# A change to a kernel

A Trainium2 kernel in raw Bass. Each change is traced through the code before it is run; then its result is given, and at the end why.

## The inputs

From the reference program:

~~~python
kernel_name = 'mk_gnn_preln_d4_gnn_r16_819a9d'
~~~

The reference program's inputs, by name, type and shape:

~~~text
x: float32 [6250, 96]
src: int32 [100000]
dst: int32 [100000]
edge_attr_32: float32 [100000, 32]
edge_type_8: int32 [100000]
L0_gnn_We: float32 [32, 96]
L0_gnn_be: float32 [96]
L0_gnn_W1: float32 [96, 96]
L0_gnn_b1: float32 [96]
L0_gnn_W2: float32 [96, 96]
L0_gnn_b2: float32 [96]
L0_gnn_gamma: float32 [96]
L0_gnn_beta: float32 [96]
L1_gnn_t_emb: float32 [1, 384]
L1_gnn_W1: float32 [96, 96]
L1_gnn_b1: float32 [96]
L1_gnn_W2: float32 [96, 96]
L1_gnn_b2: float32 [96]
L1_gnn_We: float32 [384, 96]
L1_gnn_be: float32 [96]
L2_gnn_weights: float32 [2, 8, 8, 12, 12]
L2_gnn_loop_w: float32 [2, 96, 96]
L2_gnn_bias: float32 [2, 96]
~~~

## The kernel

This version passes the check below. Parts that the changes do not touch are left out, as marked.

~~~python
import concourse.bass as bass
from concourse import mybir
from contextlib import ExitStack
F32, I32 = mybir.dt.float32, mybir.dt.int32
F16, F8, U8 = mybir.dt.float16, mybir.dt.float8e4, mybir.dt.uint8
ALU, ACT = mybir.AluOpType, mybir.ActivationFunctionType
X = mybir.AxisListType.X
P = 128
N, D, E = 6250, 96, 100000
NB = -(-N // P)
LAST = N - (NB - 1) * P
W = NB * D
ED = 32
RELS, BASES = 8, 8
SUB = D // BASES
T_DIM = 384
STEPS = 10
ALPHA, BETA = 0.1, 0.9
THETA = BETA ** STEPS + ALPHA * sum(BETA ** i for i in range(STEPS))
EC = E // P
ER = E - EC * P
ECP = EC + 1
CH = 71
NCH = EC // CH
assert NCH * CH == EC and NCH % 2 == 1
MC = 11
MCH = EC // MC
RING_S = 4
assert MCH * MC == EC and MCH % RING_S == RING_S - 1
GT = 8
SLOTS = 4
T = 832
assert T >= E // P + NB and T % (GT * SLOTS) == 0
ROUNDS = T // (GT * SLOTS)
PADT = GT
GROUPS = T // GT
RW = 4 + D
RS = D + 1
SW = 2
BANK = 512
CB = BANK // D
NQ = -(-NB // CB)
NT = -(-NB // 4)
CONSTS = 8
ZEROS = 20
WEIGHTS = 4 + 2 * (BASES + 2) + 4 + 4 + 4 + 2
SB = 7
SG = NB // SB
assert SG * SB == NB and SG == 7
GC = SB * P
PG = 2
HALF = GC // 2
PC = PG * GC
RING = 4
MOST = 16
ZS = 64.0
class Count:
    def __init__(self, sem):
        self.sem, self.value, self.kept = sem, 0, []
    def step(self, instruction):
        instruction.then_inc(self.sem, 1)
        self.value = self.value + 1
    def enter(self, i, per):
        self.kept.append((self.value, per))
        self.value = self.value + i * per
        self.at = self.value
    def leave(self, trips):
        before, per = self.kept.pop()
        self.value = before + per * trips
def build(nc, x, src, dst, edge_attr_32, edge_type_8, L0_gnn_We, L0_gnn_be, L0_gnn_W1, L0_gnn_b1,
# ... lines 71 to 73 left out
    with ctx:
        ctx.enter_context(nc.allow_non_contiguous_dma("small weights, transposed on the way"))
        def sb(name, shape, dt=F32):
            return ctx.enter_context(nc.sbuf_tensor(name, shape, dt))
        def sem(name):
            return ctx.enter_context(nc.semaphore(name))
        rec_dst = nc.dram_tensor("rec_dst", (P * T, RW), I32).ap()
        rec_src = nc.dram_tensor("rec_src", (P * T, SW), I32).ap()
        table = nc.dram_tensor("node_table", (P * NB, D), F32).ap()
        table_rel = nc.dram_tensor("relation_table", (P * NB * RELS, D), F32).ap()
        table_rows = table.rearrange("(p b) f -> p (b f)", p=P)
        table_rel_rows = table_rel.rearrange("(p b r) f -> p b (r f)", p=P, b=NB)
        counts = nc.dram_tensor("edge_counts", (SG, P, NB * GC), U8).ap()
# ... lines 87 to 90 left out
        acc = sb("edge_sums", [P, W])
# ... lines 92 to 99 left out
        tiles_dst = sb("block_of_tile_dst", [1, T + 2 * PADT], I32)
# ... lines 101 to 104 left out
        def work(k, dt=F32):
            whole, k = (tab, k) if k < 6 else (hT_whole, k)
            lo = k * ECP if k < 6 else RING_S * MC * ED + (k - 6) * ECP
            v = whole[:, lo:lo + ECP]
            return v.bitcast(dt) if dt != F32 else v
# ... lines 110 to 115 left out
        rows = sb("rows", [P, SLOTS, GT, RS])
        flat = rows[:, :, :, :].rearrange("p s t w -> p (s t w)")
        low, high = flat[:, 0:ECP].bitcast(I32), flat[:, ECP:2 * ECP].bitcast(I32)
        onehot = sb("onehot", [P, 2, GT * P])
        idx_st = sb("staged_rows", [P, SLOTS, GT], I32)
        rec_in = sb("records_in", [P, SLOTS, GT, RW], I32)
        STAGE = 4736
# ... lines 123 to 130 left out
        def bytes_of(a, lo, n, dt):
            size = 2 if dt == F16 else 1 if dt == F8 else 4
            return a[:, lo // 4:(lo + n * size) // 4].bitcast(dt) if dt != F32 else a[:, lo // 4:lo // 4 + n]
# ... lines 134 to 141 left out
        col_no = bytes_of(stage_f, rel_bytes, PC, F16)
        assert rel_bytes + PC * 2 <= STAGE * 4 and RING_S * MC * RW <= STAGE
        over = sb("over_16", [P, NB * 4])
        slot_bytes = SB * GC
# ... lines 146 to 153 left out
        before = sb("before", [P, P])
        upto = sb("upto", [NB, NB])
        places = sb("places", [P, GT * P])
        tile_no = flat[0:NB, 2 * ECP:2 * ECP + T]
        tile_ge = rec_in[0:NB, :, :, :].rearrange("p s t w -> p (s t w)")[:, 0:T].bitcast(F32)
        we_diag = sb("We_diag", [P, 4 * D])
        w1a = sb("L0_W1", [D, D])
# ... lines 161 to 173 left out
        we1 = sb("L1_We", [P, 3, D])
        t_row = sb("t_row", [P, D])
        t_sig = sb("t_sig", [P, D])
        cnt = sb("cnt", [P, NB])
        tot = sb("tot", [P, NB])
        tot_i = sb("tot_i", [P, NB], I32)
        ends = sb("ends", [P, NB])
        start = sb("start", [P, NB])
        totT = sb("totT", [NB, 1])
        totT_i = sb("totT_i", [NB, 1], I32)
        endT = sb("endT", [NB, 1])
        deg = {"dst": sb("deg_dst", [P, NB]), "src": sb("deg_src", [P, NB])}
        factors = sb("node_factors", [P, 3, NB])
        dinv, w_row, w_col = factors[:, 0, :], factors[:, 1, :], factors[:, 2, :]
        norm2 = sb("node_norm", [P, NB])
        stats = sb("stats", [P, NB, 6])
        mv = sb("mean_var", [P, NB, 2])
        rstd = sb("rstd", [P, NB])
        bstats = sb("bstats", [D, NT, 6])
        bmv = sb("bmv", [D, 2])
        bcol = sb("bcol", [D, 4])
        hist_room = onehot[:, :, :].rearrange("p s w -> p (s w)").bitcast(mybir.dt.bfloat16)
        oh_loc = hist_room[:, 0:2 * MC * P].rearrange("p (s c n) -> p s c n", s=2, c=MC)
        oh_blk = hist_room[:, 2 * MC * P:2 * MC * (P + NB)].rearrange("p (s c b) -> p s c b", s=2, c=MC)
        blk_no = flat[:, 2 * ECP + T:2 * ECP + T + MC * NB]
        place_no = sb("place_no", [P, P], F16)
        minus = sb("minus_16", [P, 1])
        most = sb("most", [P, 1])
        flag = sb("flag", [1, 1], I32)
        f1 = sb("L3_factor", [P, NB])
        f2 = sb("L3_last_factor", [P, NB])
        banks = [ctx.enter_context(nc.psum_tensor(f"bank{i}", [P, BANK], F32)) for i in range(8)]
        wide = banks[0:4]
        tbank, pbank, part = banks[0:2], banks[2:4], banks[4:8]
        summed = banks[7][:, 0:D]
        summed_and_count = banks[7][:, 0:RS]
        edge_T, edge_out = banks[6], (banks[4], banks[5], banks[3])
        consts = sem("consts")
        edges_in = sem("edges_in")
        x_in = sem("x_in")
        weights_in = sem("weights_in")
        memset_done = sem("memset_done")
        rec_zero = sem("rec_zero")
        dve_step = sem("dve_step")
        cnt_ready = sem("cnt_ready")
        tot_ready = sem("tot_ready")
        tilesT_ready = sem("tilesT_ready")
        endT_ready = sem("endT_ready")
        ge_ready = sem("ge_ready")
        off_ready = sem("off_ready")
        pos_ready = sem("pos_ready")
        sort_read = sem("sort_read")
        ea_arrived = [sem(f"ea_arrived{i}") for i in range(RING_S)]
        ea_read = sem("ea_read")
        ea_kept = sem("ea_kept")
        ea_out = sem("ea_out")
        ea_used = sem("ea_used")
        staged = sem("staged")
        scattered = [sem(f"scattered{i}") for i in range(RING_S)]
        edges_again = sem("edges_again")
        sums_zero = sem("sums_zero")
        s_staged = sem("s_staged")
        s_scattered = [sem(f"s_scattered{i}") for i in range(2)]
        last_staged = sem("last_staged")
        last_scattered = sem("last_scattered")
        by_src_in = sem("by_src_in")
        hist_ready = sem("hist_ready")
        hist_used = sem("hist_used")
        hist_out = sem("hist_out")
        idx_in = [sem(f"idx_in{i}") for i in range(SLOTS)]
        col_no_made = sem("col_no_made")
        kept = sem("kept")
        packed = sem("packed")
        checked = sem("checked")
        tiles_known = sem("tiles_known")
        oh_ready = sem("count_onehot_ready")
        oh_free = sem("count_onehot_free")
        act_begun = sem("act_begun")
        dve_begun = sem("dve_begun")
        counts_out = [sem(f"counts_out{i}") for i in range(4)]
        most_ready = sem("most_ready")
        most_ps = sem("most_ps")
        flag_ready = sem("flag_ready")
        counts_in = [sem(f"counts_in{i}") for i in range(SG)]
        slot_free = sem("slot_free")
        bank_done = sem("bank_done")
        bank_free = sem("bank_free")
        sums_used = sem("sums_used")
        z_ready = sem("z_ready")
        pe_begun = sem("pe_begun")
        sp_begun = sem("sp_begun")
        general_step = sem("general_step")
        dense_step = sem("dense_step")
        rec_arrived = [sem(f"rec_arrived{i}") for i in range(SLOTS)]
        rec_free = sem("rec_free")
        gathered = [sem(f"gathered{i}") for i in range(SLOTS)]
        onehot_ready = sem("onehot_ready")
        rows_free = sem("rows_free")
        pre_ready = sem("pre_ready")
        msg_ready = sem("msg_ready")
        pool_begun = sem("pool_begun")
        table_ready = sem("table_ready")
        table_out = sem("table_out")
        std_in = sem("std_in")
        std_out = sem("std_out")
        hT_in = [sem(f"hT_in{i}") for i in range(5)]
        hT_ps = [sem(f"hT_ps{i}") for i in range(5)]
        hT_sb = [sem(f"hT_sb{i}") for i in range(5)]
        mlp_ps = sem("mlp_ps")
        mlp_hid = sem("mlp_hid")
        mlp_ps2 = sem("mlp_ps2")
        mlp_out = sem("mlp_out")
        bn_in = sem("bn_in")
        bn_std = sem("bn_std")
        bn_ready = sem("bn_ready")
        bn_out = sem("bn_out")
        back_ps = sem("back_ps")
        back_used = sem("back_used")
        proj_ps = [sem(f"proj_ps{i}") for i in range(4)]
        proj_used = [sem(f"proj_used{i}") for i in range(4)]
        rel_ps = [sem(f"rel_ps{i}") for i in range(2)]
        rel_a = [sem(f"rel_a{i}") for i in range(2)]
        rel_b = [sem(f"rel_b{i}") for i in range(2)]
        rel_out = [[sem(f"rel_out{i}_{j}") for j in range(2)] for i in range(2)]
        t_ps = sem("t_ps")
        root_in = sem("root_in")
        root_out = sem("root_out")
        t_pre = sem("t_pre")
        t_act = sem("t_act")
        silu_in = sem("silu_in")
        silu_out = sem("silu_out")
        y_ready = sem("y_ready")
        y_out = sem("y_out")
        def blocks(a, q=None, n=CB):
            v = a[:, :].rearrange("p (b f) -> p b f", f=D)
            return v if q is None else v[:, q * n:min(NB, (q + 1) * n), :]
        def by_node(s, lo=0, hi=NB):
            return s[:, lo:hi].unsqueeze(2).broadcast_to([P, hi - lo, D])
        def by_feature(r, n):
            return r.unsqueeze(1).broadcast_to([P, n, D])
        def blocks_of(eng, tiles, t0):
            def load(at, n, most):
                return nc.values_load_multi_w_load_instructions(
                    tiles[0:1, bass.ds(t0 + at, n)], engines=(eng.engine,), min_val=0, max_val=most,
                    skip_runtime_bounds_check_because="the blocks are clamped to the last one when they are made")[1]
            return load(PADT - 1, 1, NB) + load(PADT, GT, NB - 1), load(PADT + GT, 1, NB)
        FIRST = {"L0": 0, "L1a": ROUNDS, "L1b": 2 * ROUNDS, "L2a": 3 * ROUNDS, "L2b": 4 * ROUNDS}
        L3_FIRST = 5 * ROUNDS
        block = ctx.enter_context(nc.Block())
        @block.sync
        def _(sp):
            for name, a in (("dst", dst), ("src", src), ("type", edge_type_8)):
                sp.dma_start(ints[name][:, 0:EC], a[0:EC * P].rearrange("(p c) -> p c", p=P)).then_inc(edges_in, 16)
                sp.dma_start(ints[name][0:ER, EC:ECP], a[EC * P:E].rearrange("(p c) -> p c", c=1)).then_inc(edges_in, 16)
            sp.wait_ge(memset_done, 1)
            sp.dma_start(blocks(xs)[:, 0:NB - 1, :], x[0:(NB - 1) * P, :].rearrange("(b p) f -> p b f", p=P)).then_inc(x_in, 16)
            sp.dma_start(blocks(xs)[0:LAST, NB - 1, :], x[(NB - 1) * P:N, :]).then_inc(x_in, 16)
            ea_cols = edge_attr_32[0:EC * P, :].rearrange("(p c) f -> p (c f)", p=P)
            def load_ea(slot, at, read):
                if read is not None:
                    sp.wait_ge(ea_read, read)
                sp.dma_start(ea_in[:, slot, :], ea_cols[:, bass.ds(at, MC * ED)]).then_inc(ea_arrived[slot], 16)
# ... lines 336 to 339 left out
            for l in range(2):
                for b in range(BASES):
                    to = rw[l][b * SUB:(b + 1) * SUB, :].rearrange("i (r c) -> i r c", r=RELS)[:, :, b * SUB:(b + 1) * SUB]
                    sp.dma_start(to, L2_gnn_weights[l, :, b, :, :].rearrange("r i o -> i r o")).then_inc(weights_in, 16)
                sp.dma_start(lw[l][:, :], L2_gnn_loop_w[l, :, :]).then_inc(weights_in, 16)
                sp.dma_start(bias2[:, l, :], L2_gnn_bias[l:l + 1, :].broadcast_to([P, D])).then_inc(weights_in, 16)
            for to, a in ((w1a, L0_gnn_W1), (w2a, L0_gnn_W2), (w1b, L1_gnn_W1), (w2b, L1_gnn_W2)):
                sp.dma_start(to[:, :], a).then_inc(weights_in, 16)
            for j, a in enumerate((L0_gnn_b1, L0_gnn_b2, L0_gnn_gamma, L0_gnn_beta)):
                sp.dma_start(cols[:, j:j + 1], a.rearrange("(p c) -> p c", c=1)).then_inc(weights_in, 16)
            for to, a in ((be_row, L0_gnn_be), (b1_row, L1_gnn_b1), (b2_row, L1_gnn_b2), (be1_row, L1_gnn_be)):
                sp.dma_start(to[:, :], a.rearrange("(a f) -> a f", a=1).broadcast_to([P, D])).then_inc(weights_in, 16)
            sp.dma_start(we1[:, :, :], L1_gnn_We.rearrange("(c p) f -> p c f", p=P)).then_inc(weights_in, 16)
            sp.dma_start(t_col[:, :], L1_gnn_t_emb.rearrange("a (c p) -> p (a c)", p=P)).then_inc(weights_in, 16)
# ... lines 354 to 371 left out
            with sp.Fori(0, ROUNDS) as it:
                for g in range(SLOTS):
                    sp.wait_ge(rec_free, it * SLOTS + g + 1)
                    sp.dma_start(rec_in[:, g, :, :].rearrange("p t w -> p (t w)"),
                                 rec_dst_rows[:, bass.ds((it * SLOTS + g) * (GT * RW), GT * RW)]).then_inc(rec_arrived[g], 16)
            def stage_rows(first, source):
                with sp.Fori(0, ROUNDS) as it:
                    for g in range(SLOTS):
                        sp.wait_ge(rows_free, ((first + it) * SLOTS + g + 1) * GT)
                        sp.dma_start(idx_st[:, g, :], source(it * (SLOTS * GT) + g * GT)).then_inc(idx_in[g], 16)
            sp.wait_ge(msg_ready, GROUPS)
            for k, site in enumerate(("L1a", "L1b")):
                sp.wait_ge(table_ready, 2 + k)
# ... lines 385 to 421 left out
            sp.wait_ge(y_ready, 1)
            sp.dma_start(out[0:(NB - 1) * P, :].rearrange("(b p) f -> p b f", p=P), blocks(xs)[:, 0:NB - 1, :]).then_inc(y_out, 16)
            sp.dma_start(out[(NB - 1) * P:N, :], blocks(xs)[0:LAST, NB - 1, :]).then_inc(y_out, 16)
            sp.wait_ge(y_out, 32)
        @block.gpsimd
        def _(pool):
            made = 0
            def const(ins):
                nonlocal made
                made += 1
                ins.then_inc(consts, 1)
            const(nc.gpsimd.memset(ident[:, :], 0.0))
            const(nc.gpsimd.memset(ones[:, :], 1.0))
            pool.wait_ge(consts, made)
            const(nc.gpsimd.affine_select(out=ident[:, :], in_=ident[:, :], compare_op=ALU.not_equal, fill=1.0,
                                          base=0, pattern=[[-1, P]], channel_multiplier=1))
# ... lines 438 to 448 left out
            def begin():
                pool.sem_inc(pool_begun, 1)
            at = bass.IndirectOffsetOnAxis
            def scatter_dst(slot, number):
                pool.wait_ge(staged, number)
                begin()
                for c in range(MC):
                    pool.indirect_dma_start(out=rec_dst, out_offset=at(ap=stage_pos[:, slot, c:c + 1], axis=0),
                                            in_=stage[:, slot, c, :], in_offset=None).then_inc(scattered[slot], 16)
# ... lines 458 to 466 left out
            def gather(g, source, index, width=D):
                for j in range(GT):
                    pool.indirect_dma_start(out=rows[:, g, j, 0:D], out_offset=None, in_=source,
                                            in_offset=at(ap=index(g, j), axis=0)).then_inc(gathered[g], 16)
            pool.wait_ge(table_out, 16)
            with pool.Fori(0, ROUNDS) as it:
                for g in range(SLOTS):
                    pool.wait_ge(rec_arrived[g], 16 * (it + 1))
                    pool.wait_ge(rows_free, (it * SLOTS + g + 1) * GT)
                    begin()
                    gather(g, table, lambda g, j: rec_in[:, g, j, 0:1])
            nc.gpsimd.iota(col_no, pattern=[[1, PC]], base=0, channel_multiplier=0,
                           allow_small_or_imprecise_dtypes=True).then_inc(col_no_made, 1)
            def gather_all(source, first):
                with pool.Fori(0, ROUNDS) as it:
                    for g in range(SLOTS):
                        pool.wait_ge(idx_in[g], (first - ROUNDS + it + 1) * 16)
                        begin()
                        gather(g, source, lambda g, j: idx_st[:, g, j:j + 1])
# ... lines 486 to 494 left out
            with pool.If(over_most != 0):
                nc.gpsimd.iota(tile_no[:, :], pattern=[[1, T]], base=0, channel_multiplier=0,
                               allow_small_or_imprecise_dtypes=True).then_inc(consts, 1)
                def scatter_src(slot, number):
                    pool.wait_ge(s_staged, number)
                    begin()
                    for c in range(CH):
                        pool.indirect_dma_start(out=rec_src, out_offset=at(ap=stage_pos_src[:, slot, c:c + 1], axis=0),
                                                in_=stage_src[:, slot, c, :], in_offset=None).then_inc(s_scattered[slot], 16)
# ... lines 504 to 515 left out
        def _(act):
            def std(number):
                act.wait_ge(std_in, number)
                nc.scalar.sqrt(rstd[:, :], rstd[:, :]).then_inc(std_out, 1)
            std(1)
            def keep_edges(slot, n, scattered_before=None):
                act.wait_ge(ea_read, n + 1)
                nc.scalar.copy(eaT[:, 0:2 * P], edge_T[:, 0:2 * P])
                nc.scalar.copy(eaT[0:3 * ED, 2 * P:3 * P], edge_T[0:3 * ED, 2 * P:3 * P]).then_inc(ea_kept, 1)
                if scattered_before is not None:
                    act.wait_ge(scattered[slot], scattered_before)
                act.wait_ge(ea_out, n + 1)
                for k in range(3):
                    m = min(4, MC - 4 * k)
                    last = nc.scalar.copy(stage[:, slot, 4 * k:4 * k + m, 4:RW].bitcast(F32),
                                          edge_out[k][:, 0:m * D].rearrange("p (c f) -> p c f", f=D))
                last.then_inc(ea_used, 1)
            def put_together(slot, at_col):
                nc.scalar.copy(stage[:, slot, :, 0:1], srow[:, bass.ds(at_col, MC)].unsqueeze(2))
                nc.scalar.copy(stage[:, slot, :, 1:2], rrow[:, bass.ds(at_col, MC)].unsqueeze(2))
                nc.scalar.copy(stage[:, slot, :, 2:3].bitcast(F32), dloc[:, bass.ds(at_col, MC)].unsqueeze(2))
                nc.scalar.copy(stage[:, slot, :, 3:4].bitcast(F32), sloc[:, bass.ds(at_col, MC)].unsqueeze(2))
                nc.scalar.copy(stage_pos[:, slot, :], record_row[:, bass.ds(at_col, MC)]).then_inc(staged, 1)
# ... lines 539 to 563 left out
            with act.Fori(0, ROUNDS) as it:
                for g in range(SLOTS):
                    G = it * SLOTS + g
                    act.wait_ge(rec_arrived[g], 16 * (it + 1))
                    t0 = G * GT
                    nc.scalar.copy(row_src[:, bass.ds(t0, GT)], rec_in[:, g, :, 0])
                    nc.scalar.copy(row_rel[:, bass.ds(t0, GT)], rec_in[:, g, :, 1])
                    nc.scalar.copy(loc_dst[:, bass.ds(t0, GT)], rec_in[:, g, :, 2].bitcast(F32))
                    nc.scalar.copy(src_col[:, bass.ds(t0, GT)], rec_in[:, g, :, 3].bitcast(F32))
                    act.wait_ge(pre_ready, G + 1)
                    nc.scalar.activation(rows[:, g, :, 0:D], rows[:, g, :, 0:D], ACT.Relu).then_inc(msg_ready, 1)
            def keep_transposed(n):
                for q in range(NT):
                    act.wait_ge(hT_ps[n], q + 1)
                    w = min(4, NB - 4 * q) * P
                    nc.scalar.copy(hT[:, q * BANK:q * BANK + w], tbank[q % 2][0:D, 0:w]).then_inc(hT_sb[n], 1)
# ... lines 580 to 603 left out
            def keep_sums(first, tiles):
                with act.Fori(0, ROUNDS) as it:
                    for g in range(SLOTS):
                        of, after = blocks_of(act, tiles, it * (SLOTS * GT) + g * GT)
                        of = of + after
                        for j in range(GT):
                            n = (first + it) * (SLOTS * GT) + g * GT + j
                            with act.If(of[j + 1] != of[j + 2]):
                                act.wait_ge(rows_free, n + SLOTS * GT + 1)
                                act.sem_inc(act_begun, 1)
                                nc.scalar.copy(acc[:, bass.ds(of[j + 1] * D, D)], summed).then_inc(kept, 1)
                                act.wait_ge(kept, n + 2)
                                act.sem_inc(act_begun, 1)
                            with act.Else():
                                act.sem_inc(kept, 1)
            def keep_counts(first, f):
                groups = min(PG, SG - f * PG)
                with act.Fori(0, ROUNDS) as it:
                    for g in range(SLOTS):
# ... lines 623 to 625 left out
                        for j in range(GT):
                            t, n, b = t0 + j, t0 + j + f * T, of[j + 1]
                            with act.If(b != of[j + 2]):
# ... lines 629 to 632 left out
                                for i in range(2 * groups):
                                    last = nc.scalar.copy(whole_counts[:, i * HALF:(i + 1) * HALF], wide[i][:, 0:HALF])
                                last.then_inc(kept, 1)
                                act.wait_ge(kept, (first + it) * (SLOTS * GT) + g * GT + j + 2)
                                act.wait_ge(counts_out[f], (t + 1) * 16)
                                act.sem_inc(act_begun, 1)
# ... lines 639 to 684 left out
                def put_src(slot, at_col, waits):
                    if waits is not None:
                        act.wait_ge(s_scattered[slot], waits)
                    nc.scalar.copy(stage_src[:, slot, :, 0:1], drow[:, bass.ds(at_col, CH)].unsqueeze(2))
                    nc.scalar.copy(stage_src[:, slot, :, 1:2].bitcast(F32), sloc[:, bass.ds(at_col, CH)].unsqueeze(2))
                    nc.scalar.copy(stage_pos_src[:, slot, :], record_row[:, bass.ds(at_col, CH)]).then_inc(s_staged, 1)
# ... lines 691 to 703 left out
        def _(pe):
            pe.sem_inc(rows_free, SLOTS * GT)
            pe.wait_ge(consts, CONSTS)
            def edge_product(slot, n, arrived):
                pe.wait_ge(ea_arrived[slot], arrived)
                for k in range(3):
                    m = min(4, MC - 4 * k) * ED
                    last = nc.tensor.transpose(edge_T[0:m, k * P:(k + 1) * P],
                                               ea_in[:, slot, 4 * k * ED:4 * k * ED + m], ident[:, :])
                last.then_inc(ea_read, 1)
            def edge_product_end(n, used):
                pe.wait_ge(ea_kept, n + 1)
                if used is not None:
                    pe.wait_ge(ea_used, used)
                for k in range(3):
                    m = min(4, MC - 4 * k)
                    last = nc.tensor.matmul(edge_out[k][:, 0:m * D], eaT[0:m * ED, k * P:(k + 1) * P],
                                            we_diag[0:m * ED, 0:m * D], start=True, stop=True)
                last.then_inc(ea_out, 1)
            def sort_sums(k):
                pe.wait_ge(cnt_ready, k + 1)
                nc.tensor.matmul(pbank[0][:, 0:NB], ones[:, :], cnt[:, :], start=True, stop=True)
                nc.tensor.matmul(pbank[1][:, 0:NB], before[:, :], cnt[:, :], start=True, stop=True)
                nc.tensor.matmul(tbank[0][0:NB, 0:1], cnt[:, :], ones[:, 0:1], start=True, stop=True).then_inc(tot_ready, 1)
                pe.wait_ge(tilesT_ready, k + 1)
                nc.tensor.matmul(tbank[1][0:NB, 0:1], upto[:, :], totT[:, :], start=True, stop=True).then_inc(endT_ready, 1)
                pe.wait_ge(ge_ready, k + 1)
                for half in range(2):
                    last = nc.tensor.matmul(part[half][0:1, 0:T // 2], ones[0:NB, 0:1],
                                            tile_ge[:, half * (T // 2):(half + 1) * (T // 2)], start=True, stop=True)
                last.then_inc(off_ready, 1)
            hist = pbank[0][:, 0:NB]
            def count(slot, n, columns, start=False, stop=False):
                pe.wait_ge(hist_ready, n + 1)
                for c in range(columns):
                    last = nc.tensor.matmul(hist, oh_loc[:, slot, c, :], oh_blk[:, slot, c, :],
                                            start=start and c == 0, stop=stop)
                last.then_inc(hist_used, 1)
            pe.wait_ge(weights_in, 16 * WEIGHTS)
            for n in range(RING_S):
# ... lines 744 to 747 left out
            pe.wait_ge(pos_ready, 1)
            count(0, 0, MC, start=True)
            count(1, 1, MC)
            with pe.Fori(0, MCH // RING_S - 1) as i:
# ... lines 752 to 756 left out
            for slot in range(MCH % RING_S):
                n = MCH - MCH % RING_S + slot
                edge_product(slot, n, (MCH // RING_S + 1) * 16)
                count(slot % 2, n - 2, MC)
                edge_product_end(n, n)
            count(1, MCH - 2, MC)
            count(0, MCH - 1, MC)
            count(1, MCH, 1, stop=True)
            pe.wait_ge(ea_arrived[RING_S - 1], (MCH // RING_S + 1) * 16)
            nc.tensor.transpose(edge_T[0:ED, 0:ER], ea_in[0:ER, RING_S - 1, 0:ED], ident[0:ER, 0:ER]).then_inc(ea_read, 1)
            pe.wait_ge(ea_kept, MCH + 1)
            pe.wait_ge(ea_used, MCH)
            nc.tensor.matmul(edge_out[0][0:ER, 0:D], eaT[0:ED, 0:ER], we_diag[0:ED, 0:D], start=True,
                             stop=True).then_inc(ea_out, 1)
            def sum_tiles(g, G, tiles, t0, f=None):
                of, _ = blocks_of(pe, tiles, t0)
                halves = 0 if f is None else 2 * min(PG, SG - f * PG)
                pe.wait_ge(onehot_ready, G + 1)
                def products(j, first):
                    nc.tensor.matmul(summed_and_count, onehot[:, g % 2, j * P:(j + 1) * P], rows[:, g, j, :],
                                     start=first, stop=True, skip_group_check=True).then_inc(rows_free, 1)
                    for i in range(halves):
                        last = nc.tensor.matmul(wide[i][:, 0:HALF], rows_oh[j % RING],
                                                cols_oh[j % RING][:, i * HALF:(i + 1) * HALF], start=first,
                                                stop=True, skip_group_check=True)
                    if halves:
                        last.then_inc(oh_free, 1)
                for j in range(GT):
                    if halves:
                        pe.wait_ge(oh_ready, t0 + j + f * T + 1)
                    with pe.If(of[j + 1] != of[j]):
                        pe.wait_ge(kept, G * GT + j + 1)
                        products(j, True)
                    with pe.Else():
                        products(j, False)
            pe.wait_ge(hist_out, 1)
            pe.wait_ge(tiles_known, 1)
            with pe.Fori(0, ROUNDS) as it:
                for g in range(SLOTS):
                    G = it * SLOTS + g
                    pe.wait_ge(msg_ready, G + 1)
                    sum_tiles(g, G, tiles_dst, G * GT)
            def transpose_nodes(n, a):
                pe.wait_ge(hT_in[n], 1)
                for q in range(NT):
                    if q >= 2:
                        pe.wait_ge(hT_sb[n], q - 1)
                    for b in range(4 * q, min(NB, 4 * q + 4)):
                        last = nc.tensor.transpose(tbank[q % 2][0:D, (b - 4 * q) * P:(b - 4 * q + 1) * P],
                                                   a[:, b * D:(b + 1) * D], ident[:, :])
                    last.then_inc(hT_ps[n], 1)
            transpose_nodes(0, h)
            for q in range(NT):
                w = min(4, NB - 4 * q) * P
                at_q = slice(q * BANK, q * BANK + w)
                pe.wait_ge(hT_sb[0], NT)
                if q >= 2:
                    pe.wait_ge(mlp_out, q - 1)
                nc.tensor.matmul(part[q % 2][0:D, 0:w], w1a[:, :], hT[:, at_q], start=True, stop=True).then_inc(mlp_ps, 1)
                pe.wait_ge(mlp_hid, q + 1)
                nc.tensor.matmul(part[2 + q % 2][0:D, 0:w], w2a[:, :], hT[:, at_q], start=True, stop=True).then_inc(mlp_ps2, 1)
            for q in range(NQ):
                pe.wait_ge(bn_out, min(NT, -(-((q + 1) * CB) // 4)))
                if q >= 2:
                    pe.wait_ge(back_used, q - 1)
                for b in range(CB * q, min(NB, CB * q + CB)):
                    last = nc.tensor.transpose(pbank[q % 2][:, (b - CB * q) * D:(b - CB * q + 1) * D],
                                               hT[:, b * P:(b + 1) * P], ident[0:D, 0:D])
                last.then_inc(back_ps, 1)
            pe.wait_ge(back_used, NQ)
            for c in range(3):
                last = nc.tensor.matmul(pbank[0][:, 0:D], t_rep[:, c, :], we1[:, c, :], start=(c == 0), stop=(c == 2))
            last.then_inc(t_ps, 1)
            def project(n, w_, tn):
                for q in range(NQ):
                    pe.wait_ge(hT_sb[tn], NT)
                    if q >= 2:
                        pe.wait_ge(proj_used[n], q - 1)
                    for b in range(CB * q, min(NB, CB * q + CB)):
                        last = nc.tensor.matmul(pbank[q % 2][:, (b - CB * q) * D:(b - CB * q + 1) * D],
                                                hT[:, b * P:(b + 1) * P], w_[:, :], start=True, stop=True)
                    last.then_inc(proj_ps[n], 1)
            def sum_edges(first, tiles, f=None):
                with pe.Fori(0, ROUNDS) as it:
                    for g in range(SLOTS):
                        pe.wait_ge(gathered[g], (first + it + 1) * (16 * GT))
                        sum_tiles(g, (first + it) * SLOTS + g, tiles, it * (SLOTS * GT) + g * GT, f)
                pe.wait_ge(kept, (first + ROUNDS) * (SLOTS * GT) + 1)
            transpose_nodes(1, h)
            pe.wait_ge(t_pre, 1)
            project(0, w1b, 1)
            pe.wait_ge(proj_used[0], NQ)
            sum_edges(FIRST["L1a"], tiles_dst, 0)
            transpose_nodes(2, acc)
            project(1, w2b, 2)
            pe.wait_ge(proj_used[1], NQ)
            sum_edges(FIRST["L1b"], tiles_dst, 1)
            for l, site in enumerate(("L2a", "L2b")):
                transpose_nodes(3 + l, h)
                project(2 + l, lw[l], 3 + l)
                pe.wait_ge(proj_used[2 + l], NQ)
                for b in range(NB):
# ... lines 859 to 862 left out
                    for half in range(2):
                        last = nc.tensor.matmul(pair[half][:, 0:4 * D], hT[:, b * P:(b + 1) * P],
                                                rw[l][:, half * 4 * D:(half + 1) * 4 * D], start=True, stop=True)
                    last.then_inc(rel_ps[l], 1)
                pe.wait_ge(rel_a[l], NB)
                pe.wait_ge(rel_b[l], NB)
                sum_edges(FIRST[site], tiles_dst, 2 + l)
            pe.wait_ge(most_ready, 1)
            nc.tensor.matmul(banks[6][0:1, 0:1], most[:, :], ones[:, 0:1], start=True, stop=True).then_inc(most_ps, 1)
            pe.wait_ge(flag_ready, 1)
            over_most = pe.value_load(flag[0:1, 0:1], min_val=0, max_val=1)
            with pe.If(over_most == 0):
                pe.sem_inc(slot_free, SG - 1)
                pe.sem_inc(bank_done, SB)
                with pe.Fori(0, STEPS) as k:
                    with pe.Fori(0, SG) as g:
                        n = k * SG + g
                        for c in range(SG):
                            pe.wait_ge(z_ready, k * SG + c + 1)
                            pe.wait_ge(counts_in[c], (n + 1) * 16)
                            for j in range(SB):
# ... lines 884 to 892 left out
                                if c == SG - 1:
                                    last.then_inc(bank_done, 1)
                            if c < SG - 1:
                                last.then_inc(slot_free, 1)
            with pe.Else():
                sort_sums(1)
                pe.wait_ge(tiles_known, 2)
                with pe.Fori(0, STEPS) as k:
                    sum_edges(L3_FIRST + k * ROUNDS, tiles_dst)
        @block.vector
        def _(dve):
            chain = Count(dve_step)
            def then(ins):
                chain.step(ins)
                dve.wait_ge(chain.sem, chain.value)
            V = nc.vector
# ... lines 909 to 937 left out
            def places_and_blocks(key, loc, row):
                then(V.memset(blk[key][:, EC:ECP], 2.0 * NB))
                then(V.memset(loc[:, EC:ECP], 0.0))
                for lo, hi, n in ((0, EC, P), (EC, ECP, ER)):
                    a = ints[key][0:n, lo:hi]
                    then(V.tensor_scalar(low[0:n, lo:hi], a, P - 1, None, ALU.bitwise_and))
                    then(V.tensor_scalar(high[0:n, lo:hi], a, 7, None, ALU.logical_shift_right))
                    then(V.tensor_copy(blk[key][0:n, lo:hi], high[0:n, lo:hi]))
                    then(V.tensor_scalar(loc[0:n, lo:hi], low[0:n, lo:hi], 1.0, None, ALU.add))
                    if row is not None:
                        then(V.scalar_tensor_tensor(row[0:n, lo:hi], low[0:n, lo:hi], float(NB), high[0:n, lo:hi],
                                                    ALU.mult, ALU.add))
# ... lines 950 to 957 left out
            def sort(k, key):
# ... lines 959 to 978 left out
                dve.wait_ge(off_ready, k + 1)
                then(V.memset(tiles_dst[:, :].bitcast(F32), 0.0))
                then(V.tensor_scalar(tiles_dst[:, :], tiles_dst[:, :], float(NB), None, ALU.add))
                for half in range(2):
                    lo = PADT + half * (T // 2)
                    then(V.tensor_scalar(tiles_dst[0:1, lo:lo + T // 2], part[half][0:1, 0:T // 2], float(NB - 1), None, ALU.min))
                for b in range(NB):
                    then(V.tensor_scalar(eq, blk[key], float(b), None, ALU.is_equal))
                    then(V.tensor_tensor_scan(cum, eq, zero_row, start[:, b:b + 1], ALU.add, ALU.add))
                    then(V.copy_predicated(pos_f, eq, cum))
                then(V.tensor_copy(low, pos_f))
                then(V.tensor_scalar(high, low, 7, None, ALU.logical_shift_right))
                then(V.tensor_scalar(low, low, P - 1, None, ALU.bitwise_and))
                V.scalar_tensor_tensor(record_row[:, :], low, float(T), high, ALU.mult, ALU.add).then_inc(pos_ready, 1)
                dve.wait_ge(pos_ready, k + 1)
            then(V.memset(pos_f, 0.0))
            sort(0, "dst")
            dve.sem_inc(tiles_known, 1)
            def histogram(slot, c0, n, used):
                if used is not None:
                    dve.wait_ge(hist_used, used)
                lc = places[:, 0:P].unsqueeze(1).broadcast_to([P, n, P])
                bc = blk_no[:, 0:n * NB].rearrange("p (c b) -> p c b", c=n)
                V.tensor_tensor(oh_loc[:, slot, 0:n, :], lc,
                                sloc[:, bass.ds(c0, n)].unsqueeze(2).broadcast_to([P, n, P]), ALU.is_equal)
                V.tensor_tensor(oh_blk[:, slot, 0:n, :], bc,
                                blk["src"][:, bass.ds(c0, n)].unsqueeze(2).broadcast_to([P, n, NB]),
                                ALU.is_equal).then_inc(hist_ready, 1)
            histogram(0, 0, MC, None)
            histogram(1, MC, MC, None)
            with dve.Fori(0, (MCH - 3) // 2) as i:
                for s in range(2):
                    histogram(s, (2 * i + s + 2) * MC, MC, 2 * i + s + 1)
            histogram(0, (MCH - 1) * MC, MC, MCH - 2)
            histogram(1, EC, 1, MCH - 1)
            dve.wait_ge(hist_used, MCH + 1)
            then(V.tensor_copy(deg["src"][:, :], pbank[0][:, 0:NB]))
            dve.sem_inc(hist_out, 1)
            V.memset(rows[:, :, :, D:RS], 1.0).then_inc(sums_zero, 1)
            V.tensor_tensor(blocks(tab), blocks(h), by_feature(be_row[:, :], NB), ALU.add).then_inc(table_ready, 1)
            def make_onehot(g, G, places_of):
                dve.wait_ge(rows_free, (G + SLOTS - 1) * GT)
                V.tensor_tensor(onehot[:, g % 2, :].rearrange("p (t n) -> p t n", t=GT),
                                places[:, :].rearrange("p (t n) -> p t n", t=GT),
                                places_of.unsqueeze(2).broadcast_to([P, GT, P]), ALU.is_equal).then_inc(onehot_ready, 1)
            with dve.Fori(0, ROUNDS) as it:
                for g in range(SLOTS):
                    G = it * SLOTS + g
                    dve.wait_ge(rec_arrived[g], 16 * (it + 1))
                    make_onehot(g, G, rec_in[:, g, :, 2].bitcast(F32))
                    of, after = blocks_of(dve, tiles_dst, G * GT)
                    of = of + after
                    dve.wait_ge(gathered[g], (it + 1) * (16 * GT))
                    V.tensor_tensor(rows[:, g, :, 0:D], rows[:, g, :, 0:D], rec_in[:, g, :, 4:RW].bitcast(F32),
                                    ALU.add).then_inc(pre_ready, 1)
                    for j in range(GT):
                        n = G * GT + j
                        with dve.If(of[j + 1] != of[j + 2]):
                            dve.wait_ge(rows_free, n + SLOTS * GT + 1)
                            V.tensor_copy(deg["dst"][:, bass.ds(of[j + 1], 1)], summed_and_count[:, D:RS])
                            V.tensor_copy(acc[:, bass.ds(of[j + 1] * D, D)], summed).then_inc(kept, 1)
                            dve.wait_ge(kept, n + 2)
                            dve.sem_inc(dve_begun, 1)
                        with dve.Else():
                            dve.sem_inc(kept, 1)
                    dve.wait_ge(msg_ready, G + 1)
                    dve.sem_inc(rec_free, 1)
            dve.wait_ge(kept, T + 1)
            def count_onehots(f, t0):
                width = min(PG, SG - f * PG) * GC
                for j in range(GT):
                    n = t0 + j + f * T
                    dve.wait_ge(oh_free, n + 1)
                    V.tensor_scalar(cols_oh[j % RING][:, 0:width], col_no[:, 0:width], src_col[:, bass.ds(t0 + j, 1)], None,
                                    ALU.is_equal)
                    V.tensor_scalar(rows_oh[j % RING], place_no[:, :], loc_dst[:, bass.ds(t0 + j, 1)], None,
                                    ALU.is_equal).then_inc(oh_ready, 1)
            def sum_edges(first, places_of, f=None):
                with dve.Fori(0, ROUNDS) as it:
                    for g in range(SLOTS):
                        t0 = it * (SLOTS * GT) + g * GT
                        make_onehot(g, (first + it) * SLOTS + g, places_of(t0))
                        if f is not None:
                            count_onehots(f, t0)
                dve.wait_ge(kept, (first + ROUNDS) * (SLOTS * GT) + 1)
                if f is not None:
                    dve.wait_ge(oh_free, (f + 1) * T + RING)
                    then(V.tensor_scalar(src_col[:, :], src_col[:, :], -float(PC), None, ALU.add))
            V.tensor_tensor(h[:, :], h[:, :], acc[:, :], ALU.add).then_inc(hT_in[0], 1)
            for q in range(NT):
                w = min(P * 4, N - q * BANK)
                dve.wait_ge(mlp_out, q + 1)
                V.bn_stats(bstats[:, q, :], hT[:, q * BANK:q * BANK + w]).then_inc(dve_step, 1)
            chain.value = chain.value + NT
            dve.wait_ge(dve_step, chain.value)
            then(V.bn_aggr(bmv[:, :], bstats[:, :, :].rearrange("p q s -> p (q s)")))
            V.tensor_scalar(bcol[:, 0:1], bmv[:, 1:2], 1e-5, None, ALU.add).then_inc(bn_in, 1)
            dve.wait_ge(bn_std, 1)
            then(V.reciprocal(bcol[:, 3:4], bcol[:, 0:1]))
            then(V.tensor_tensor(bcol[:, 1:2], bcol[:, 3:4], cols[:, 2:3], ALU.mult))
            then(V.tensor_tensor(bcol[:, 3:4], bmv[:, 0:1], bcol[:, 1:2], ALU.mult))
            V.tensor_tensor(bcol[:, 2:3], cols[:, 3:4], bcol[:, 3:4], ALU.subtract).then_inc(bn_ready, 1)
            for q in range(NQ):
                n = min(CB, NB - CB * q)
                dve.wait_ge(back_ps, q + 1)
                a = blocks(xs, q)
                V.tensor_tensor(a, a, pbank[q % 2][:, 0:n * D].rearrange("p (b f) -> p b f", f=D), ALU.add).then_inc(back_used, 1)
            dve.wait_ge(back_used, NQ)
# ... lines 1087 to 1090 left out
            dve.sem_inc(oh_free, RING)
            then(V.tensor_scalar(dinv, deg["dst"][:, :], 1.0, None, ALU.add))
            then(V.tensor_scalar(norm2[:, :], deg["dst"][:, :], 1.0, None, ALU.max))
            then(V.tensor_scalar(w_row, deg["src"][:, :], 1.0, None, ALU.max))
            then(V.tensor_copy(w_col, norm2[:, :]))
            then(V.reciprocal(norm2[:, :], norm2[:, :]))
# ... lines 1097 to 1107 left out
            def projected(n, scale, row):
                for q in range(NQ):
                    m = min(CB, NB - CB * q)
                    dve.wait_ge(proj_ps[n], q + 1)
                    p = pbank[q % 2][:, 0:m * D].rearrange("p (b f) -> p b f", f=D)
                    if scale is not None:
                        V.tensor_tensor(blocks(tab, q), p, by_node(scale, CB * q, CB * q + m), ALU.mult).then_inc(proj_used[n], 1)
                    else:
                        V.tensor_tensor(blocks(tab, q), p, by_feature(row, m), ALU.add).then_inc(proj_used[n], 1)
                dve.wait_ge(proj_used[n], NQ)
            for n, row in ((0, b1_row), (1, b2_row)):
# ... lines 1119 to 1164 left out
                def split(c):
                    a = blocks(acc)[:, c * SB:(c + 1) * SB, :]
                    zc = z[:, c * SB:(c + 1) * SB, :]
                    then(V.tensor_copy(zc[:, :, 0:D], a))
                    V.tensor_tensor(zc[:, :, D:2 * D], a, zc[:, :, 0:D], ALU.subtract).then_inc(z_ready, 1)
                def finish(n, g):
                    dve.wait_ge(bank_free, n * SB + 2 * SB)
                    t3 = total.rearrange("p (b f) -> p b f", f=D)
                    then(V.tensor_tensor(t3, sums[:, :, 0:D], sums[:, :, D:2 * D], ALU.add))
                    dve.sem_inc(sums_used, 1)
                    then(V.tensor_tensor(t3, t3, f1[:, bass.ds(g * SB, SB)].unsqueeze(2).broadcast_to([P, SB, D]), ALU.mult))
                    then(V.tensor_tensor(acc[:, bass.ds(g * (SB * D), SB * D)], total,
                                         h[:, bass.ds(g * (SB * D), SB * D)], ALU.add))
# ... lines 1178 to 1223 left out
_INS = ["x", "src", "dst", "edge_attr_32", "edge_type_8", "L0_gnn_We", "L0_gnn_be", "L0_gnn_W1", "L0_gnn_b1",
        "L0_gnn_W2", "L0_gnn_b2", "L0_gnn_gamma", "L0_gnn_beta", "L1_gnn_t_emb", "L1_gnn_W1", "L1_gnn_b1",
        "L1_gnn_W2", "L1_gnn_b2", "L1_gnn_We", "L1_gnn_be", "L2_gnn_weights", "L2_gnn_loop_w", "L2_gnn_bias"]
def kernel(**inputs):
# ... lines 1228 to 1233 left out
    for name in _INS:
        a = _np.ascontiguousarray(inputs[name])
        arrays[f"in_{name}"] = a
        args.append(nc.dram_tensor(f"in_{name}", a.shape, _mybir.dt.from_np(a.dtype), kind="ExternalInput").ap())
    args.append(nc.dram_tensor("out_x", (N, D), _mybir.dt.float32, kind="ExternalOutput").ap())
# ... lines 1239 to 1242 left out
~~~

## The check

Each version is built for the chip and then run in the instruction-level simulator with its race detector on. The run must end, and the outputs must be finite and agree with the reference within bounds. A version can fail by a data race, a semaphore race, a deadlock, NaN or inf, wrong values, a read of memory that it has not written, or a refusal by the build. The simulator fills memory that was never written with NaN and refuses most reads of bytes that still belong to an earlier tile.

## Change 1, to the kernel above

~~~diff
--- before.py
+++ after.py
@@ -207,6 +207,8 @@
         tbank, pbank, part = banks[0:2], banks[2:4], banks[4:8]
         summed = banks[7][:, 0:D]
         summed_and_count = banks[7][:, 0:RS]
+        def tile_sum(g, j):
+            return wide[2 * (g % 2) + j // 4][:, (j % 4) * RS:(j % 4 + 1) * RS]
         edge_T, edge_out = banks[6], (banks[4], banks[5], banks[3])
         consts = sem("consts")
         edges_in = sem("edges_in")
@@ -273,6 +275,8 @@
         msg_ready = sem("msg_ready")
         pool_begun = sem("pool_begun")
         table_ready = sem("table_ready")
+        tile_added = sem("tile_added")
+        sum_added = sem("sum_added")
         table_out = sem("table_out")
         std_in = sem("std_in")
         std_out = sem("std_out")
@@ -790,12 +794,16 @@
                     with pe.Else():
                         products(j, False)
             pe.wait_ge(hist_out, 1)
-            pe.wait_ge(tiles_known, 1)
+            pe.sem_inc(tile_added, 2)
             with pe.Fori(0, ROUNDS) as it:
                 for g in range(SLOTS):
                     G = it * SLOTS + g
+                    pe.wait_ge(onehot_ready, G + 1)
                     pe.wait_ge(msg_ready, G + 1)
-                    sum_tiles(g, G, tiles_dst, G * GT)
+                    pe.wait_ge(tile_added, G + 1)
+                    for j in range(GT):
+                        nc.tensor.matmul(tile_sum(g, j), onehot[:, g % 2, j * P:(j + 1) * P], rows[:, g, j, :],
+                                         start=True, stop=True).then_inc(rows_free, 1)
             def transpose_nodes(n, a):
                 pe.wait_ge(hT_in[n], 1)
                 for q in range(NT):
@@ -1021,29 +1029,41 @@
                 V.tensor_tensor(onehot[:, g % 2, :].rearrange("p (t n) -> p t n", t=GT),
                                 places[:, :].rearrange("p (t n) -> p t n", t=GT),
                                 places_of.unsqueeze(2).broadcast_to([P, GT, P]), ALU.is_equal).then_inc(onehot_ready, 1)
-            with dve.Fori(0, ROUNDS) as it:
+            V.memset(deg["dst"][:, :], 0.0)
+            V.memset(acc[:, :], 0.0).then_inc(sums_zero, 1)
+            dve.wait_ge(sums_zero, 2)
+            def add_messages(it, g, G):
+                dve.wait_ge(rec_arrived[g], 16 * (it + 1))
+                make_onehot(g, G, rec_in[:, g, :, 2].bitcast(F32))
+                dve.wait_ge(gathered[g], (it + 1) * (16 * GT))
+                V.tensor_tensor(rows[:, g, :, 0:D], rows[:, g, :, 0:D], rec_in[:, g, :, 4:RW].bitcast(F32),
+                                ALU.add).then_inc(pre_ready, 1)
+            def add_tiles(g, G):
+                t0 = G * GT
+                of = nc.values_load_multi_w_load_instructions(
+                    tiles_dst[0:1, bass.ds(PADT + t0, GT)], engines=(dve.engine,), min_val=0, max_val=NB - 1,
+                    skip_runtime_bounds_check_because="the blocks are clamped to the last one when they are made")[1]
+                for j in range(GT):
+                    dve.wait_ge(rows_free, t0 + SLOTS * GT + j + 1)
+                    dve.wait_ge(sum_added, t0 + j + 1)
+                    a, n = acc[:, bass.ds(of[j] * D, D)], deg["dst"][:, bass.ds(of[j], 1)]
+                    V.tensor_tensor(n, n, tile_sum(g, j)[:, D:RS], ALU.add)
+                    last = V.tensor_tensor(a, a, tile_sum(g, j)[:, 0:D], ALU.add).then_inc(sum_added, 1)
+                dve.wait_ge(sum_added, t0 + GT + 1)
+                dve.sem_inc(tile_added, 1)
+                dve.sem_inc(rec_free, 1)
+            dve.sem_inc(sum_added, 1)
+            add_messages(0, 0, 0)
+            for g in range(1, SLOTS):
+                add_messages(0, g, g)
+                add_tiles(g - 1, g - 1)
+            with dve.Fori(0, ROUNDS - 1) as i:
                 for g in range(SLOTS):
-                    G = it * SLOTS + g
-                    dve.wait_ge(rec_arrived[g], 16 * (it + 1))
-                    make_onehot(g, G, rec_in[:, g, :, 2].bitcast(F32))
-                    of, after = blocks_of(dve, tiles_dst, G * GT)
-                    of = of + after
-                    dve.wait_ge(gathered[g], (it + 1) * (16 * GT))
-                    V.tensor_tensor(rows[:, g, :, 0:D], rows[:, g, :, 0:D], rec_in[:, g, :, 4:RW].bitcast(F32),
-                                    ALU.add).then_inc(pre_ready, 1)
-                    for j in range(GT):
-                        n = G * GT + j
-                        with dve.If(of[j + 1] != of[j + 2]):
-                            dve.wait_ge(rows_free, n + SLOTS * GT + 1)
-                            V.tensor_copy(deg["dst"][:, bass.ds(of[j + 1], 1)], summed_and_count[:, D:RS])
-                            V.tensor_copy(acc[:, bass.ds(of[j + 1] * D, D)], summed).then_inc(kept, 1)
-                            dve.wait_ge(kept, n + 2)
-                            dve.sem_inc(dve_begun, 1)
-                        with dve.Else():
-                            dve.sem_inc(kept, 1)
-                    dve.wait_ge(msg_ready, G + 1)
-                    dve.sem_inc(rec_free, 1)
-            dve.wait_ge(kept, T + 1)
+                    G = (i + 1) * SLOTS + g
+                    add_messages(i + 1, g, G)
+                    add_tiles((g - 1) % SLOTS, G - 1)
+            add_tiles(SLOTS - 1, GROUPS - 1)
+            dve.sem_inc(kept, T)
             def count_onehots(f, t0):
                 width = min(PG, SG - f * PG) * GC
                 for j in range(GT):
~~~

### Trace

1. The diff, hunk by hunk.
 - `tile_sum(g, j)`: names 97 columns of `wide[2 * (g % 2) + j // 4]`, banks 0 to 3.
 - Two semaphores, `tile_added` and `sum_added`.
 - PE, first message loop: drops the `tiles_known` wait and `sum_tiles`; adds `pe.sem_inc(tile_added, 2)`, two waits per group, and eight start/stop matmuls per group, each raising `rows_free`.
 - DVE: zeroes `deg["dst"]` and `acc`, and raises `sums_zero` a second time.
 - DVE loop: split into `add_messages` and `add_tiles`, with tiles one group behind. The conditional copies become read-modify-write adds. The `kept` steps become one `sem_inc(kept, T)`. The direct `msg_ready` wait before `rec_free` goes.

2. Shapes. RS = 97, so j % 4 = 3 ends at column 388, inside 512. g even gives banks 0 and 1; g odd gives banks 2 and 3. Each matmul has 128 stationary columns and 97 moving columns, and writes fp32. Each DVE add takes one SBUF input and one PSUM input and writes SBUF, which is legal. Semaphores number roughly 150 against the 256 on the core, of which some are reserved. These close.

3. Earlier users of banks 0 to 3. Does a reader remain when PE writes group 0? `hist` is `pbank[0]`, bank 2; DVE copies it through `then(...)` before raising `hist_out`, and PE waits `hist_out`. `edge_out[2]` is bank 3; its last full chunk was released by `pe.wait_ge(ea_used, MCH)` before the tail matmul, which itself uses bank 4. The sort's reads of `tbank` and `pbank` precede `pos_ready` on DVE. These reads are closed by `hist_out` and `ea_used`.

4. Group handshake. PE raises `tile_added` to 2 and waits for G + 1. G = 0 needs 1, G = 1 needs 2, and G = 2 needs 3, which is the increment after `add_tiles` of group 0. Group 2 reuses group 0's banks 0 and 1. Middle: G = 50 needs 51, so groups 0 to 48 have been added. Last: G = 103 needs 104, so groups 0 to 101 have been added. Bank reuse across groups is ordered. The two incrementing engines cannot meet the same wait out of order: DVE's first increment needs `rows_free` from a matmul that follows PE's own `sem_inc`.

5. Deadlock question. DVE runs messages 0, messages 1, tiles 0, messages 2, tiles 1, messages 3, tiles 2, then in the loop messages 4, tiles 3, and so on. `make_onehot` for G waits `(G + 3) * 8`; for G = 4 that is 56, with 32 initial plus 24 tiles, so groups 0 to 2 are complete. PE can reach them because tiles 0 and 1 are already added. `rec_in` slot 0 for G = 4 needs `rec_free` raised for group 0, which comes with tiles 0, before messages 4. Its gather needs `rows_free` at 40, met by group 0's eight matmuls. The last trip has i = 24, G = 103, then tiles 102; the final call adds tiles 103. No cycle appears.

6. The removed `msg_ready` wait. `rec_free` lets SP overwrite `rec_in`. ACT's four copies from that slot precede its Relu, PE's matmul waits `msg_ready`, and DVE waits on that matmul's `rows_free`. The order survives through PE. The removed `tiles_known` wait guarded PE's register loads, absent from the new loop; later PE loads follow this loop, hence DVE work after the sort.

7. Accumulation on DVE. `sum_added` starts at 1. Tile n waits n + 1 and its `acc` add increments it, so an add to the same block starts only after the previous `acc` add ends; ScalarE and VectorE queues are strict FIFO, and the degree add stands in front of the signalling add. The zeroing is waited through `sums_zero` at 2: one increment from the ones in `rows`, one from the `acc` memset. The final add is waited at t0 + 9 before `h + acc`. `last` is unused and harmless.

8. Values. Summing each tile into its own block gives the same totals as accumulation in PSUM. `of` reads PADT + t0, the tile's own block, clamped to 48. Four matmuls with `start=True` in one bank clear written bits of each other but not data, and none accumulates, so earlier tiles survive. Degree is column 96, the ones. Those values agree with the old loop.

9. `kept`. The old loop's T increments took it from the 1 implied by `dve.wait_ge(kept, T + 1)` to 833. The new single increment of 832 gives the same, and is issued before the `hT_in[0]` add on which later ACT and PE work depends. L1a's first PE wait is 104 * 8 + 0 + 1 = 833, satisfied. The first L1a tile starts fresh because the entry before it is NB.

10. Within one group, is a bank held by two engines? `add_tiles` waits `rows_free, t0 + SLOTS * GT + j + 1`. For group 0, j = 0 that is 33, met when the first matmul alone is complete. PE issues the next matmul with no wait between: `for j in range(GT): nc.tensor.matmul(tile_sum(g, j), ...)`. Tile 1 goes to columns 97 to 193 of bank 0, all 128 partitions, while DVE may read columns 0 to 96 of bank 0 on the same partitions.

11. Does another semaphore hold DVE until the bank is finished? `sum_added` is DVE's own. `tile_added` holds PE only between groups. In `add_messages(G)`, the waits `rec_arrived`, `rows_free` and `gathered` come before `add_tiles(G-1)`; its `rows_free` wait reaches only group G - 2. Nothing orders tile 1's write of group G - 1 with the read of tile 0. The same holds for j = 0, 1, 2 against later tiles of one bank, and for j = 4, 5, 6. The last tile of each bank is safe.

12. Do disjoint columns save it? The Trainium skill's PSUM page states that a TensorE write with a VectorE read on one bank and quadrant raises `PSUM_COLLISION` even at disjoint columns, and that guarding must be by bank and quadrant. The old code kept this: `summed` was read only at a block's end, and PE waited `kept` before its next matmul in bank 7. That wait is gone with `sum_tiles`.

13. Could timing hide it? Eight indirect gathers per group are slow, and DVE waits for the next group's gather before adding, so PE may often have finished the eight matmuls. A check by ordering would still see an unordered pair; a check by bytes or by overlap in time might not.

14. Forecast. Values, counts and progress hold. The fault left is the per-tile `rows_free` wait, which lets DVE read a bank that PE is still filling, from the first group on. A PSUM bank conflict is the expected first failure, with a pass possible if slow gathers keep the engines apart or only overlapping bytes are compared.

Verdict before the run: it fails with a data race (chance of passing: 37 in 100).

### Result

The version failed with a data race.

~~~text
PsumBankConflict: PSUM bank conflict (core 0): DVE READ(bank0) and the earlier PE WRITE(bank0) both use PSUM bank 0, partitions 0-31, and nothing orders them: the earlier instruction is PE instruction #1220 and engine DVE is only synchronized with PE instructions through #1217.
Prior Instruction I-12325 :  PE Matmult out=[dt.float32@bank0_set+291:[[512, 128], [1, 97]]] in=[dt.float32@rows_set+291:[[3104, 128], [1, 97]], dt.float32@onehot_set+384:[[2048, 128], [1, 128]]] start_tensor_calc=True stop_tensor_calc=True tile_size=(128, 128) tile_position=(0, 0)  update:S[rows_free]++1
Current Instruction I-18586 : DVE TensorTensor out=[dt.float32@deg_dst_set:R[DVE_tmp_18589][[49, 128], [1, 1]]] in=[dt.float32@deg_dst_set:R[DVE_tmp_18589][[49, 128], [1, 1]], dt.float32@bank0_set+96:[[512, 128], [1, 1]]] op=AluOpType.add 
~~~

## Trying a fix

Steps 10 and 11 found this. DVE's degree read at `bank0_set+96` is tile 0's column; PE #1220 writes `bank0_set+291`, tile 3's. DVE is synchronized only through #1217, tile 0's matmul. The `rows_free` wait must cover all four matmuls of the bank.

~~~diff
--- before.py
+++ after.py
@@ -1045,5 +1045,5 @@
                     skip_runtime_bounds_check_because="the blocks are clamped to the last one when they are made")[1]
                 for j in range(GT):
-                    dve.wait_ge(rows_free, t0 + SLOTS * GT + j + 1)
+                    dve.wait_ge(rows_free, t0 + SLOTS * GT + (j // 4 + 1) * 4)
                     dve.wait_ge(sum_added, t0 + j + 1)
                     a, n = acc[:, bass.ds(of[j] * D, D)], deg["dst"][:, bass.ds(of[j], 1)]
~~~

Tiles 0 to 3 now wait for 36 plus `t0`, and tiles 4 to 7 for 40 plus `t0`, so PE has left each bank before DVE reads it. The last count is 824 + 40 = 864, exactly what PE supplies, and no matmul of a group waits for that group's adds. `tile_added` still guards bank reuse. The remaining risk is a hidden fault in the single `kept` step or in left-out users of `acc`; both look ordered. Chance of passing: 88 in 100.

The patched version passed the check.

The run confirms that the wait for the whole bank removes the conflict and that no second fault follows in the simulator; the patched version was not run on a chip. It cures the fault. It gives up the overlap of DVE's reads with PE's later matmuls in the same bank, which was the fault itself. "both look ordered" is partly a guess, since lines that may use `acc` are left out.

## Why change 1 failed

The rule is the one on the Trainium skill's PSUM page: accesses of two engines are kept apart by bank and quadrant, whichever columns they touch. Before the change, DVE read `summed` at a block's end, and PE's next matmul into that bank waited on `kept`. A chip would be harmed whenever the write and the read overlap in time; slow gathers might hide it.

The trace in hindsight. The forecast was right. Steps 10 to 12 decided it and hold. The result settles step 13's doubt: the checker objects to an unordered pair in one bank. The patched version's pass supports steps 4, 5, 7 and 8 in the simulator only. Step 5's `rec_free` count and step 9's starting value of `kept` rest on seeds in left-out lines.

To carry over. When a change packs several independent matmul outputs into one PSUM bank and evacuates them one by one, check that every matmul into that bank is ordered before or after each read of the same bank and quadrant, not only the matmul whose tile is read. Either the reader waits for the matmuls, as in the patch, or the later matmul waits for the reader, as `kept` did before.
